# A change to a kernel

A Trainium2 kernel in Tile for eight cores. Each change is traced through the code before it is run; then its result is given, and at the end why.

## The reference

~~~python
import numpy as np
import jax
import jax.numpy as jnp
def _softmax(x, axis=-1):
    return jax.nn.softmax(x, axis=axis)
def _gelu(x):
    return jax.nn.gelu(x, approximate=True)
def _silu(x):
    return jax.nn.silu(x)
def _sigmoid(x):
    return jax.nn.sigmoid(x)
def _layernorm(x, axis=-1, eps=1e-5):
    m = jnp.mean(x, axis=axis, keepdims=True)
    v = jnp.var(x, axis=axis, keepdims=True)
    return (x - m) / jnp.sqrt(v + eps)
def _scatter_add(tgt, idx, src, axis=0):
    return tgt.at[idx].add(src)
def _segment_sum(src, seg, n):
    return jax.ops.segment_sum(src, seg, n)
kernel_name = 'mk_rec_standalone_d1_rec_724ae1'
def setup_float32(seed: int = 0):
    np.random.seed(seed)
    _w = jnp.asarray
    def _rec_inputs():
        import jax
        import jax.numpy as jnp
        _rk = jax.random.key(0)
        r_feature_emb = 7.22013e-05 + 1.00017 * jax.random.normal(jax.random.fold_in(_rk, 1), (4096, 32, 64), jnp.float32)
        return r_feature_emb
    r_feature_emb = _rec_inputs()
    def _L0_rec_setup():
        import jax, jax.numpy as jnp
        import numpy as np
        from itertools import combinations
        NUM_FIELDS = 32
        EMBED = 64
        PAIRS = np.array(list(combinations(range(NUM_FIELDS), 2)), dtype=np.int32)
        key = jax.random.key(0)
        k1, k2 = jax.random.split(key)
        feature_emb = jax.random.normal(k1, (4096, NUM_FIELDS, EMBED), dtype=jnp.float32)
        W = jax.random.normal(k2, (PAIRS.shape[0], EMBED, EMBED), dtype=jnp.float32) * (1.0 / np.sqrt(EMBED))
        return {'feature_emb': feature_emb, 'W': W}
    _L0_rec_all = _L0_rec_setup()
    _L0_rec_in = {k: v for k, v in _L0_rec_all.items() if k in ('W', )}
    del _L0_rec_all
    return {
        "r_feature_emb": r_feature_emb,
        "L0_rec_W": _L0_rec_in["W"],
    }
def reference_float32(r_feature_emb, L0_rec_W):
    import jax
    import jax.numpy as jnp
    def _L0_rec_ref(feature_emb, W):
        import jax, jax.numpy as jnp
        import numpy as np
        from itertools import combinations
        NUM_FIELDS = 32
        EMBED = 64
        PAIRS = np.array(list(combinations(range(NUM_FIELDS), 2)), dtype=np.int32)
        idx_i = jnp.asarray(PAIRS[:, 0])
        idx_j = jnp.asarray(PAIRS[:, 1])
        v_i = feature_emb[:, idx_i, :]
        v_j = feature_emb[:, idx_j, :]
        proj = jnp.einsum('bpe,pfe->bpf', v_i, W)
        return proj * v_j
    y = _L0_rec_ref(r_feature_emb, L0_rec_W)
    return y
_drawn_inputs = setup_float32
def setup_float32(seed=0):
    import zlib
    import numpy as np
    out = dict(_drawn_inputs(seed))
    spreads = {}
    factors = {}
    for name, (base, spread) in spreads.items():
        noise = np.random.default_rng([zlib.crc32(name.encode()), seed]).standard_normal(out[name].shape)
        drawn = base * np.exp(spread * noise) if base else spread * noise
        out[name] = jnp.asarray(drawn.astype(out[name].dtype))
    for name, factor in factors.items():
        out[name] = (out[name] * factor).astype(out[name].dtype)
    return out
def setup_inputs():
    return {k: jnp.asarray(v).astype(jnp.bfloat16) for k, v in setup_float32(0).items()}
def reference(**inputs):
    out = reference_float32(**{k: v.astype(jnp.float32) for k, v in inputs.items()})
    return jax.tree.map(lambda v: v.astype(jnp.bfloat16), out)
~~~

## The kernel

This version passes the check below.

~~~python
from contextlib import ExitStack
from concourse import bass, mybir
from concourse.libnrt import PhysicalAddress, get_dma_mask_from_physical, logical_to_physical_core_id
from concourse.masks import make_identity
NF = 32
E = 64
NP = 496
CP = 32
SUB = 8
HEAD = 2 * SUB
NEAR = HEAD + 1
NT = 4
NB = 3
LAG = 2
GROUPS = [list(range(8))]
ARRIVAL = [(1, 2), (4, 5, 6), (3, 7)]
STEADY = [(1, 2), (4, 5, 6, 3, 7)]
OPENING = 2
LENDER = 4
BORROWERS = (0, 1)
BF = mybir.dt.bfloat16
F32 = mybir.dt.float32
ENG = mybir.EngineType
OFF = [i * (NF - 1) - i * (i - 1) // 2 for i in range(NF)]
def input_shard_spec():
    return {"r_feature_emb": (("core_a", "core_b", "hbm"), None, None)}
def segments(p0, p1):
    out = []
    for i in range(NF - 1):
        lo, hi = max(p0, OFF[i]), min(p1, OFF[i] + NF - 1 - i)
        if lo < hi:
            out.append((i, lo, hi, i + 1 + lo - OFF[i]))
    return out
def chip_cores(arm):
    me = arm.logical % 8
    return me, [logical_to_physical_core_id(arm.logical - me + r, arm.node_id_4) for r in range(8)]
def kernel(tc, ins, outs):
    nc = tc.nc
    x = ins["r_feature_emb"].rearrange("(t b) f e -> t b (f e)", b=128)
    w = ins["L0_rec_W"].rearrange("p f e -> (p f) e")
    out = outs[0].rearrange("(k t b) p f -> k t b (p f)", b=128, t=NT)
    chunks = [(0, HEAD)] + [(p, p + CP) for p in range(HEAD, NP, CP)]
    rounds = [(c, t) for c in range(len(chunks)) for t in range(NT)]
    with (
        tc.sbuf_pool(name="const", bufs=1) as const,
        tc.sbuf_pool(name="wt", bufs=2) as wt_pool,
        tc.sbuf_pool(name="xt", bufs=4) as xt_pool,
        tc.sbuf_pool(name="stage", bufs=6) as st_pool,
        tc.sbuf_pool(name="slots", bufs=1) as sl_pool,
        tc.psum_pool(name="pt", bufs=2) as pt_pool,
        tc.psum_pool(name="pm", bufs=3) as pm_pool,
        tc.manual_schedule(engines={ENG.SP, ENG.PE, ENG.Activation, ENG.DVE, ENG.Pool}),
        ExitStack() as stack,
    ):
        slots = [[None] + [sl_pool.tile([128, CP * E], BF, name=f"slot{b}_{p}") for p in range(1, 8)] for b in range(NB)]
        wns = [const.tile([128, (b - a) // SUB, 4, E], BF, name=f"wn{a}") for a, b in chunks]
        cc = stack.enter_context(
            tc.collective(
                replica_groups=GROUPS,
                shared_outs=[s[:] for sl in slots for s in sl[1:]] + [wn[:] for wn in wns[1:]],
                sems=2 + 2 + NB + OPENING * len(ARRIVAL) + (NB - OPENING) * len(STEADY),
                alternate_barrier_sems=True,
            )
        )
        books, done, credit, pool = cc.sems[:2], cc.sems[2:4], cc.sems[4 : 4 + NB], cc.sems[4 + NB :]
        landed = [[pool.pop() for _ in (ARRIVAL if b < OPENING else STEADY)] for b in range(NB)]
        def arrivals(rnd):
            return ARRIVAL if rnd < OPENING else STEADY
        warm = const.tile([128, 1], BF, name="warm")
        nc.vector.memset(warm[:], 0.0)
        nc.scalar.copy(warm[:], warm[:])
        ident = const.tile([128, 128], BF, name="ident")
        make_identity(nc, ident[:])
        xs = [const.tile([128, NEAR * E], BF, name=f"x{t}") for t in range(NT)]
        far = const.tile([128, NT, (NF - NEAR) * E], BF, name="far")
        near = NEAR * E
        first = (SUB + 1) * E
        def load_w(c, **kw):
            p0, p1 = chunks[c]
            src = w[p0 * E : p1 * E, :].rearrange("(u q s) e -> q u (s e)", q=128, s=4)
            nc.sync.dma_start(out=wns[c][:].rearrange("q u s e -> q u (s e)"), in_=src, **kw)
        def load_x(t, a, b, **kw):
            nc.sync.dma_start(out=xs[t][:, a:b], in_=x[t][:, a:b], **kw)
        def load_far(**kw):
            nc.sync.dma_start(out=far[:], in_=x[:, :, near:].rearrange("t b c -> b t c"), **kw)
        def field(t, i, n=1):
            src, lo = (xs[t][:], i) if i < NEAR else (far[:, t, :], i - NEAR)
            return src[:, lo * E : (lo + n) * E]
        load_w(0)
        load_x(0, 0, first)
        load_x(0, first, near)
        for t in range(1, NT):
            load_x(t, 0, near)
        pid = nc.sync.partition_id()
        root = pid == 0
        peer = pid != 0
        reader = pid > BORROWERS[-1]
        load_w(1, cond=reader)
        load_far(cond=root)
        def flip_w(c, wt, u, m, copies):
            ps = pt_pool.tile([E, 8, 128], BF, name="ps")
            for k in range(m):
                for s in range(4):
                    nc.tensor.transpose(ps[:, 4 * k + s, :], wns[c][:, u + k, s, :], ident[:])
            for k in range(m):
                copies[k](
                    wt[:, (u + k) * 512 : (u + k + 1) * 512].rearrange("e (q s) -> e q s", s=4),
                    ps[:, 4 * k : 4 * k + 4, :].rearrange("e s q -> e q s"),
                )
        def flip_x(c, t, copy):
            fields = [i for i, *_ in segments(*chunks[c])]
            ps = pt_pool.tile([E, 8, 128], BF, name="ps")
            xt = xt_pool.tile([E, 8, 128], BF, name="xt")
            for k, i in enumerate(fields):
                nc.tensor.transpose(ps[:, k, :], field(t, i), ident[:])
            copy(xt[:, : len(fields), :], ps[:, : len(fields), :])
            return xt, fields[0]
        def project(c, xt, i0, wt, pm, h, b):
            p0, p1 = chunks[c]
            for i, lo, hi, j in segments(b, b + SUB):
                nc.tensor.matmul(
                    pm[:, (lo - h) * E : (hi - h) * E],
                    xt[:, i - i0, :],
                    wt[:, (lo - p0) * E : (hi - p0) * E],
                    start=True,
                    stop=True,
                )
        def scale(c, t, st, pm, h, a, b):
            p0, p1 = chunks[c]
            for i, lo, hi, j in segments(a, b):
                cut = min(max(lo + NEAR - j, lo), hi)
                for u, v in ((lo, cut), (cut, hi)):
                    if u < v:
                        nc.vector.tensor_mul(
                            st[:, (u - p0) * E : (v - p0) * E],
                            pm[:, (u - h) * E : (v - h) * E],
                            field(t, j + u - lo, v - u),
                        )
        def store(k, c, t, src, a, b):
            p0, p1 = chunks[c]
            nc.sync.dma_start(
                out=out[k, t][:, a * E : b * E], in_=src[:, (a - p0) * E : (b - p0) * E], cond=root
            )
        stages = []
        def loan(rnd):
            c = rnd // 2 if rnd else 1
            return (c, LENDER) if rnd == 0 or rnd % 2 == 0 and 2 <= c < len(chunks) else (None, None)
        def settle(rnd):
            lent, lender = loan(rnd)
            for arm in tc.SwitchCoreId([ENG.Pool], n=128):
                me, phys = chip_cores(arm)
                if me:
                    used = [stages[rnd][:]]
                    n = get_dma_mask_from_physical(arm.pa.phys, phys[0]).bit_count()
                    if me == lender:
                        used.append(wns[lent][:])
                        n += sum(get_dma_mask_from_physical(arm.pa.phys, phys[q]).bit_count() for q in BORROWERS)
                    cc.wait_inc(done[rnd % 2], n, acquire_for_writing=used, block_collective=True)
                elif rnd >= NB:
                    cc.wait_inc(done[rnd % 2], 7, block_collective=True)
        def exchange(rnd):
            c, t = rounds[rnd]
            p0, p1 = chunks[c]
            cols = (p1 - p0) * E
            buf = rnd % NB
            sl = slots[buf]
            st = stages[rnd]
            lent, lender = loan(rnd)
            for arm in tc.SwitchCoreId([ENG.Pool], n=128):
                me, phys = chip_cores(arm)
                def path(r):
                    to = PhysicalAddress.from_phys(phys[r], node_id=arm.node_id_4)
                    return to, get_dma_mask_from_physical(arm.pa.phys, phys[r])
                to, mask = path(0 if me else 1)
                late = 1 if rnd == 2 else loan(rnd - 1)[0] if rnd > 2 else None
                if me in BORROWERS[1:] and late:
                    n = get_dma_mask_from_physical(phys[LENDER], phys[me]).bit_count()
                    cc.wait_inc(books[late % 2], n, acquire=[wns[late][:]], block_collective=True)
                if me:
                    (group,) = [g for g, who in enumerate(arrivals(rnd)) if me in who]
                    if rnd >= NB:
                        cc.wait_inc(credit[buf], 1, block_collective=True)
                    cc.remote_dma(
                        sl[me][:, :cols],
                        st[:, :cols],
                        remote_sem=landed[buf][group],
                        local_sem=done[rnd % 2],
                        dma_engine_mask=mask,
                        pid=to.pnc,
                        routing_id=to.rid,
                    )
                    if me == lender:
                        for q in BORROWERS:
                            to, mask = path(q)
                            cc.remote_dma(
                                wns[lent][:],
                                wns[lent][:],
                                remote_sem=books[lent % 2] if q else landed[buf][group],
                                local_sem=done[rnd % 2],
                                dma_engine_mask=mask,
                                pid=to.pnc,
                                routing_id=to.rid,
                            )
                else:
                    if rnd >= NB:
                        signals, free = [], 0xFFFF
                        for p in range(1, 8):
                            to, mask = path(p)
                            bit = mask & free & -(mask & free)
                            free &= ~bit
                            signals.append(
                                bass.RemoteDMATransfer(
                                    srcs=[],
                                    dsts=[bass.Dst(None, rid=to.rid, pnc=to.pnc, write_sem=credit[buf].sem)],
                                    dma_engine_mask=bit,
                                )
                            )
                        nc.gpsimd.clobber_nop([nc.gpsimd.lower_ap(s[:]) for s in sl[1:]])
                        cc.remote_dma_fused(signals, local_sem=done[rnd % 2])
                    elif rnd == 0:
                        cc.wait_entry_barrier(synchronizes=[])
                    for g, who in enumerate(arrivals(rnd)):
                        n = sum(
                            get_dma_mask_from_physical(phys[p], phys[0]).bit_count() * (2 if p == lender else 1)
                            for p in who
                        )
                        got = [sl[p][:] for p in who] + ([wns[lent][:]] if lender in who else [])
                        cc.wait_inc(landed[buf][g], n, acquire=got)
        def drain(rnd, who):
            c, t = rounds[rnd]
            for p in who:
                store(p, c, t, slots[rnd % NB][p], *chunks[c])
        near_peers, side_peers, far_peers = ARRIVAL
        order = {1: [(0, near_peers)], 3: [(1, who) for who in ARRIVAL]}
        for k in range(2, len(rounds)):
            order.setdefault(min(k + LAG, len(rounds) - 1), []).extend((k, who) for who in arrivals(k))
        wt = None
        pieces = [0, 1, *range(len(rounds) - 6, len(rounds))]
        for rnd, (c, t) in enumerate(rounds):
            p0, p1 = chunks[c]
            n = (p1 - p0) // SUB
            if rnd == 0:
                wt = wt_pool.tile([E, CP * E], BF, name="wt")
                flip_w(c, wt, 0, 1, [nc.scalar.copy])
                flips = [flip_x(c, t, nc.vector.tensor_copy)]
                flip_w(c, wt, 1, 1, [nc.vector.tensor_copy])
            elif t == 0:
                wt = wt_pool.tile([E, CP * E], BF, name="wt")
                for u in range(0, n, 2):
                    flip_w(c, wt, u, 2, [nc.scalar.copy] * 2)
            if 0 < rnd < len(rounds) - 1:
                flips.append(flip_x(*rounds[rnd + 1], nc.scalar.copy))
            xt, i0 = flips[rnd]
            st = st_pool.tile([128, CP * E], BF, name="st")
            stages.append(st)
            step = 2 * SUB if c else SUB
            for h in range(p0, p1, step):
                pm = pm_pool.tile([128, 2 * SUB * E], F32, name="pm")
                for b in range(h, h + step, SUB):
                    project(c, xt, i0, wt, pm, h, b)
                if rnd == 0 and h == p0:
                    flips.append(flip_x(*rounds[1], nc.scalar.copy))
                scale(c, t, st, pm, h, h, h + step)
                if rnd in pieces:
                    store(0, c, t, st, h, h + step)
            if rnd not in pieces:
                store(0, c, t, st, p0, p1)
            if rnd >= 2:
                settle(rnd - 2)
            if rnd == NB:
                for who in (side_peers, far_peers):
                    drain(0, who)
            exchange(rnd)
            if rnd == 2:
                load_far(cond=peer)
            if 2 <= rnd - 1 < len(chunks):
                load_w(rnd - 1, cond=reader)
            for k, who in order.get(rnd, ()):
                drain(k, who)
        for k in range(len(rounds) - 2, len(rounds)):
            settle(k)
~~~

## The check

Each version is built for the chip and then run in the instruction-level simulator with its race detector on. The run must end, and the outputs must be finite and agree with the reference within bounds. A version can fail by a data race, a semaphore race, a deadlock, NaN or inf, wrong values, a read of memory that it has not written, or a refusal by the build. The simulator fills memory that was never written with NaN and refuses most reads of bytes that still belong to an earlier tile. Tile gives a tile its slot at its first write; tiles of one tag take their slots in the order in which the code first writes them, while other ready work may be reordered; a deadlock over slots is found when the kernel is built.

## Change 1, to the kernel above

~~~diff
--- before.py
+++ after.py
@@ -58,11 +58,11 @@
             tc.collective(
                 replica_groups=GROUPS,
                 shared_outs=[s[:] for sl in slots for s in sl[1:]] + [wn[:] for wn in wns[1:]],
-                sems=2 + 2 + NB + OPENING * len(ARRIVAL) + (NB - OPENING) * len(STEADY),
+                sems=3 + OPENING * len(ARRIVAL) + (NB - OPENING) * len(STEADY),
                 alternate_barrier_sems=True,
             )
         )
-        books, done, credit, pool = cc.sems[:2], cc.sems[2:4], cc.sems[4 : 4 + NB], cc.sems[4 + NB :]
+        books, done, credit, *pool = cc.sems
         landed = [[pool.pop() for _ in (ARRIVAL if b < OPENING else STEADY)] for b in range(NB)]
         def arrivals(rnd):
             return ARRIVAL if rnd < OPENING else STEADY
@@ -155,9 +155,9 @@
                     if me == lender:
                         used.append(wns[lent][:])
                         n += sum(get_dma_mask_from_physical(arm.pa.phys, phys[q]).bit_count() for q in BORROWERS)
-                    cc.wait_inc(done[rnd % 2], n, acquire_for_writing=used, block_collective=True)
+                    cc.wait_inc(done, n, acquire_for_writing=used, block_collective=True)
                 elif rnd >= NB:
-                    cc.wait_inc(done[rnd % 2], 7, block_collective=True)
+                    cc.wait_inc(done, 7, block_collective=True)
         def exchange(rnd):
             c, t = rounds[rnd]
             p0, p1 = chunks[c]
@@ -175,16 +175,16 @@
                 late = 1 if rnd == 2 else loan(rnd - 1)[0] if rnd > 2 else None
                 if me in BORROWERS[1:] and late:
                     n = get_dma_mask_from_physical(phys[LENDER], phys[me]).bit_count()
-                    cc.wait_inc(books[late % 2], n, acquire=[wns[late][:]], block_collective=True)
+                    cc.wait_inc(books, n, acquire=[wns[late][:]], block_collective=True)
                 if me:
                     (group,) = [g for g, who in enumerate(arrivals(rnd)) if me in who]
                     if rnd >= NB:
-                        cc.wait_inc(credit[buf], 1, block_collective=True)
+                        cc.wait_inc(credit, 1, block_collective=True)
                     cc.remote_dma(
                         sl[me][:, :cols],
                         st[:, :cols],
                         remote_sem=landed[buf][group],
-                        local_sem=done[rnd % 2],
+                        local_sem=done,
                         dma_engine_mask=mask,
                         pid=to.pnc,
                         routing_id=to.rid,
@@ -195,8 +195,8 @@
                             cc.remote_dma(
                                 wns[lent][:],
                                 wns[lent][:],
-                                remote_sem=books[lent % 2] if q else landed[buf][group],
-                                local_sem=done[rnd % 2],
+                                remote_sem=books if q else landed[buf][group],
+                                local_sem=done,
                                 dma_engine_mask=mask,
                                 pid=to.pnc,
                                 routing_id=to.rid,
@@ -211,12 +211,12 @@
                             signals.append(
                                 bass.RemoteDMATransfer(
                                     srcs=[],
-                                    dsts=[bass.Dst(None, rid=to.rid, pnc=to.pnc, write_sem=credit[buf].sem)],
+                                    dsts=[bass.Dst(None, rid=to.rid, pnc=to.pnc, write_sem=credit.sem)],
                                     dma_engine_mask=bit,
                                 )
                             )
                         nc.gpsimd.clobber_nop([nc.gpsimd.lower_ap(s[:]) for s in sl[1:]])
-                        cc.remote_dma_fused(signals, local_sem=done[rnd % 2])
+                        cc.remote_dma_fused(signals, local_sem=done)
                     elif rnd == 0:
                         cc.wait_entry_barrier(synchronizes=[])
                     for g, who in enumerate(arrivals(rnd)):
@@ -265,8 +265,8 @@
                     store(0, c, t, st, h, h + step)
             if rnd not in pieces:
                 store(0, c, t, st, p0, p1)
-            if rnd >= 2:
-                settle(rnd - 2)
+            if rnd >= 1:
+                settle(rnd - 1)
             if rnd == NB:
                 for who in (side_peers, far_peers):
                     drain(0, who)
@@ -277,5 +277,4 @@
                 load_w(rnd - 1, cond=reader)
             for k, who in order.get(rnd, ()):
                 drain(k, who)
-        for k in range(len(rounds) - 2, len(rounds)):
-            settle(k)
+        settle(len(rounds) - 1)
~~~

### Trace

1. The hunks in order.
- The `sems=` count falls from 2+2+3+8 = 15 to 3+8 = 11, and `books, done, credit, *pool = cc.sems` leaves one semaphore for each of the three roles.
- `settle` waits on the single `done`, with the same counts n and 7.
- Core 1's late-weights wait uses the single `books`. The peers' credit wait uses the single `credit`. `local_sem` becomes `done`.
- The lender's two extra transfers use `books` (core 1) or `landed` (core 0), and `done`.
- Root's seven signals write `credit.sem`, and the fused send counts on `done`.
- `settle(rnd - 2)` for rnd >= 2 becomes `settle(rnd - 1)` for rnd >= 1.
- The closing loop becomes `settle(len(rounds) - 1)`.
No tile, bank, pool tag or shape changes.

2. Semaphore count. `OPENING * len(ARRIVAL)` is 2*3 = 6 and `(NB - OPENING) * len(STEADY)` is 1*2 = 2, so 3+8 = 11. The unpacking leaves 8 in `pool`, which is a list because of the star, so `pool.pop()` is legal. `landed` pops 3, 3 and 2, which is 8. The unpacking closes exactly.

3. Is every round settled once? There are 1+15 = 16 chunks, so 64 rounds. The loop gives settle(0) at rnd 1, settle(1) at rnd 2, up to settle(62) at rnd 63. The final line gives settle(63). Each `stages[rnd]` exists by then, because `stages.append(st)` ran in an earlier trip.

4. Can two rounds' sends meet one `done` wait? On a peer, the Pool order is send(0), settle(0), send(1), settle(1), and so on, since `settle(rnd - 1)` stands before `exchange(rnd)`. The wait takes the whole count n of round rnd-1: the mask's bit count, plus two more paths when `me == lender`. Trip 4 on core 4 issues three transfers on `done`, and settle(4) at rnd 5 waits for the sum of all three. The next increment can only come from a send issued after that wait, which `block_collective=True` also orders. On root, the sends exist from rnd 3, seven one-bit signals each; settle(3) at rnd 4 waits 7 before the signals of rnd 4. Rounds 0 to 2 send nothing on root and `elif rnd >= NB` skips them. One round is in flight at a time, and this closes `done`.

5. Can the credit of round r+1 reach a peer before it has consumed that of round r? This is the main danger, since `credit[buf]` previously kept three rounds apart. Root's Pool text in exchange(3) is the `clobber_nop` on the slots, the seven signals, then `cc.wait_inc(landed[buf][g], n, acquire=got)` for every group. Groups (1,2) and (4,5,6,3,7) cover all seven peers. A peer in rnd 3 executes `cc.wait_inc(credit, 1, block_collective=True)` before `cc.remote_dma(... remote_sem=landed[buf][group])`. The landed count of round 3 is therefore full only after all seven peers passed their credit wait. Root's signals of rnd 4 come later on the Pool queue than that wait.

6. A qualification to step 5: the landed wait lacks `block_collective=True`. If it did not hold back the later fused send, only the `clobber_nop` would order credit r, and it reaches back to the drain of round r-3; credits 3, 4 and 5 could then pile up on one semaphore. The printed code places the wait inside `tc.SwitchCoreId([ENG.Pool], ...)` with Pool under `tc.manual_schedule`, so it stands in Pool's own instruction stream, ahead of the next round's signals. A semaphore wait executed by that sequencer stops what follows it. The helper's body is not printed, so some doubt remains, but the printed placement supports the order.

7. `books` on core 1. The lender sends wns[1] at rnd 0, then wns[2] at rnd 4, wns[3] at rnd 6, up to wns[15] at rnd 30. Core 1 waits at rnd 2 (late 1), at rnd 5 (loan(4) gives 2), at rnd 7 (3), and at rnd 31 (15). Can the increment for wns[3] arrive before the wait for wns[2]? Core 4's rnd 6 send stands behind its credit of rnd 6. Root sends that after landed of rnd 5 is full, which includes core 1's rnd 5 transfer, and that transfer is issued after core 1's `books` wait of rnd 5. The chain is complete. For the first pair, wns[2] at rnd 4 needs credit 4, hence landed of rnd 3, hence core 1 past its wait of rnd 2. Core 0's copy counts on `landed`, with the factor 2 for the lender, as before.

8. `landed` is not altered, but it depends on the credits. Rounds 0, 1 and 2 use the three separate sets without credit. Round 3 reuses set 0 only after its credit, sent after root waited for rounds 0 to 2.

9. Does the earlier settle make a cycle? Suppose even that Pool, in settle(rnd-1), had to wait for SP's store of `stages[rnd-1]`. That store is earlier in program order. SP before it holds drains of older rounds, whose landed waits are earlier on Pool. Every local edge points backward in the code. Across cores, settle(rnd-1) needs only completion of sends already issued. Root's landed wait of rnd needs credit rnd, which root sent above it in the same trip. Core 1's rnd 5 wait needs core 4's rnd 4 send. No edge points to a later round, so no deadlock follows.

10. Stage and weight lifetimes. `st_pool` has 6 buffers; settling one round earlier only frees a stage sooner, and only after its `done` count, so the sent bytes are not overwritten early. `used.append(wns[lent][:])` at settle(4), now in rnd 5, precedes the flips of chunk 2 at rnd 8. settle(0) at rnd 1 precedes those of chunk 1 at rnd 4. The lender's wns[2] is loaded at the end of rnd 3, before the rnd 4 send.

11. Weighing. Arithmetic, data movement and space are untouched, so values, NaN and capacity are unlikely failures. The riskiest new access is the shared `credit` increment of round r+1 against the wait of round r; root's `cc.wait_inc(landed[buf][g], n, acquire=got)` for all seven peers closes it, with `books` hanging on the same chain. The remaining risk is a semaphore race should that wait not hold back Pool's next send. The forecast is a pass.

Verdict before the run: it passes the check (chance of passing: 80 in 100).

### Result

The version failed with a semaphore race.

~~~text
concourse.bass_interp.WorkerRaceCondition: Worker process crashed during simulation: 2 (exit code 1), 3 (exit code 1), 4 (exit code 1), 5 (exit code 1), 6 (exit code 1), 7 (exit code 1), 8 (exit code 1)
Worker 2 raised bass_rust.SemaphoreRace: core 0 (I-1606) increments semaphore 103:collective_2_88 from 1 to 2 and is ordered neither after Pool (I-79775)'s wait for it >= 1 nor after core 0 (I-1137) (incremented it to 1), which that wait counted: on hardware it may land first and be what that wait saw instead.
(The other workers' errors are in this exception's `raised`, and on stderr.)
~~~

## Trying a fix

Step 6 found this fault and then dismissed it. Root's increment of 103 to 2 is `credit`'s second, unordered after the peer's Pool wait for 1. Root's `landed` `cc.wait_inc` executes nothing on Pool. Making it blocking there orders each next signal after all seven credit waits, and protects `books`.

~~~diff
--- before.py
+++ after.py
@@ -226,5 +226,5 @@
                         )
                         got = [sl[p][:] for p in who] + ([wns[lent][:]] if lender in who else [])
-                        cc.wait_inc(landed[buf][g], n, acquire=got)
+                            cc.wait_inc(landed[buf][g], n, acquire=got, block_collective=True)
         def drain(rnd, who):
             c, t = rounds[rnd]
~~~

Root's Pool now sends no credit of round r+1 before every peer's round r data has landed, so each peer has passed its credit wait, and core 1 its `books` wait. Eleven semaphores and all buffers stay. The new risk is a cycle on root's Pool, but round r's data needs only credits sent above that wait and earlier drains. A further race hidden by the first one is possible but unlikely. Chance of passing: 90 in 100.

The patched version was refused by the build.

~~~text
File "kernel.py", line 228
cc.wait_inc(landed[buf][g], n, acquire=got, block_collective=True)
IndentationError: unexpected indent
~~~

### A second try, on top of the first

The run shows nothing about the first cause: the build refused the version before anything was simulated, so the patch fell short in form only. The message names line 228, the patched `cc.wait_inc(landed[buf][g], n, acquire=got, block_collective=True)`, and reports an unexpected indent. That line stands four columns deeper than `got = [sl[p][:] for p in who] + ...`, the statement before it in the body of `for g, who in enumerate(arrivals(rnd)):`, and no statement opens a block between the two. The repair has to put the call at the same depth as `got`. The blocking wait itself stays, since root's next credit signals must still be held until all seven peers' `landed` counts of the round are full.

~~~diff
--- before.py
+++ after.py
@@ -226,5 +226,5 @@
                         )
                         got = [sl[p][:] for p in who] + ([wns[lent][:]] if lender in who else [])
-                            cc.wait_inc(landed[buf][g], n, acquire=got, block_collective=True)
+                        cc.wait_inc(landed[buf][g], n, acquire=got, block_collective=True)
         def drain(rnd, who):
             c, t = rounds[rnd]
~~~

The call now stands at the depth of `got`, so the file parses and the wait runs once per group. Root's Pool then holds the signals of round r+1 until every peer has passed its credit wait of round r, and core 1 its `books` wait. The new risk is a cycle through root's Pool, but each wait needs only credits sent above it and drains of older rounds. A second hidden race remains possible. Chance of passing: 88 in 100.

The patched version passed the check.

The pass confirms that blocking `landed` waits remove the race; the patched version was not run on a chip. It cures the fault and keeps eleven semaphores. The same line closes the `books` gap, so no other place needs mending, though no run tested that part alone. It gives up an overlap: root's Pool can no longer send round r+1's signals while round r is still landing.

## Why change 1 failed

By the tools' rule, a `cc.wait_inc` on one of `cc.sems` without `block_collective=True` executes nothing on Pool: here it delays later accesses to its `acquire=` buffers, not root's signals of the next round. Before the change, `credit[buf]` and `books[late % 2]` supplied the distance: their next increments stand behind the `clobber_nop`, hence behind drains that need the transfers sent after the earlier waits.

On a chip only the checker objects: both credits leave root after round 0's drains, so either one truthfully frees buffer 0.

The trace in hindsight. Step 6 went wrong. It raised the missing `block_collective=True` and closed it with the claim that the wait "stands in Pool's own instruction stream". The printed code adds that flag to the `done`, `credit` and `books` waits and omits it on `landed`; that contrast called for carrying step 6's own alternative through. Its guess that only the `clobber_nop` would then order the credits was right.

Step 5's conclusion falls with it. Step 7 is false too: credit 4 follows round 1's drains, not the landing of round 3, so core 1 need not be past its `books` wait of round 2; likewise credit 6 proves round 3, not round 5. In the patched version the blocking wait makes both chains real.

Step 8's reason is wrong, since credit 3 waits only for `drain(0)`. Step 9 likewise treats landed waits as standing on Pool. Step 11 repeats the closing claim of steps 5 and 7 and is false with them. Step 4 holds, as the `done` waits do carry the flag.

To carry over. When remote semaphores are merged into one, trace each later increment back to the receiver's earlier wait, or to the increments which that wait counted, using only edges that execute: a `cc.wait_inc` on one of `cc.sems` without `block_collective=True` orders accesses to its acquired buffers, and does not by itself hold the same collective's later sends or signals that name none of those buffers.
